# Cross-attention block with layer norm and quantised feed-forward over sixteen sequences

A Trainium2 kernel in raw Bass, and a series of changes to it. Each change is traced through the code, then its result is given.

The kernel runs three stages in turn: `keys_and_values` projects the context, `attention` normalises the input and applies cross-attention, and `feed_forward` normalises that result and applies two quantised layers. In `feed_forward` every engine runs its own stream over 16 sequences of `NF` = 16 tiles. For each tile `fc1` fills the four `g_bank` tensors, the Scalar and Vector engines sum them into `y`, form `th` and split the product into the HI and LO parts of `a`, and `fc2` accumulates into `acc`. `y`, `th` and `a` have two halves chosen by tile parity, and `x2` has two slots chosen by sequence parity. Counting semaphores raised on completion order the engines, and the next sequence's statistics, rows and transposes are slotted into the tiles of the current one.

## The inputs

The reference program's inputs, by name, type and shape:

~~~text
x: float32 [16, 512, 512]
ctx_1024: float32 [16, 77, 512]
mask_Bx1xSxS2_ik0: int32 [16, 1, 512, 77]
L0_xattn_w_q: float32 [512, 512]
L0_xattn_b_q: float32 [512]
L0_xattn_w_k: float32 [512, 512]
L0_xattn_b_k: float32 [512]
L0_xattn_w_v: float32 [512, 512]
L0_xattn_b_v: float32 [512]
L0_xattn_w_out: float32 [512, 512]
L0_xattn_b_out: float32 [512]
L0_ffn_ln_gamma: float32 [512]
L0_ffn_ln_beta: float32 [512]
L0_ffn_fc1_q: int32 [512, 2048]
L0_ffn_fc1_scales: float32 [4, 2048]
L0_ffn_fc1_bias: float32 [2048]
L0_ffn_fc2_q: int32 [2048, 512]
L0_ffn_fc2_scales: float32 [16, 512]
L0_ffn_fc2_bias: float32 [512]
~~~

## The kernel

This version passes the check below. Parts that the changes do not touch are left out, as marked.

~~~python
from contextlib import ExitStack
import concourse.bass as bass
from concourse import mybir
F32 = mybir.dt.float32
F32R = mybir.dt.float32r
I32 = mybir.dt.int32
ALU = mybir.AluOpType
ACT = mybir.ActivationFunctionType
AX = mybir.AxisListType
P = 128
HI, LO = 0, 1
PASSES = ((HI, HI), (HI, LO), (LO, HI))
BATCH, SEQ, DM = 16, 512, 512
KEYS = 77
HEADS, DK = 16, 32
FF = 2048
EPS = 1e-5
ZERO_POINT = 128.0
SCALE = float(DK) ** -0.5
MASKED = -1.0e30
TT = SEQ // P
KT = DM // P
HG = P // DK
GK = HG * KEYS
NF = FF // P
CUTS = (0, 103, 206, GK)
CTX = BATCH * KEYS
CHUNK_B = 4
CHUNK = CHUNK_B * KEYS
LAST = BATCH - 1
LOADS = 4
def value_pieces():
    out = []
    for t in range(3):
        for j in range(HG):
            a, b = max(CUTS[t], j * KEYS), min(CUTS[t + 1], (j + 1) * KEYS)
            if a < b:
                out.append((t, a - CUTS[t], a - j * KEYS, b - a, j))
    return out
def wait(eng, sem, value):
    if isinstance(value, int) and value <= 0:
        return
    eng.wait_ge(sem, value)
def by_parity(b, par):
    return b - par if par else b
def one(ap, b):
    return ap[b:b + 1] if isinstance(b, int) else ap[bass.ds(b, 1)]
def keys_and_values(nc, outer, ctxT, wT, b_k, b_v, k_dram, v_dram, w_q, w_o, k_diag, v_diag):
    ROWS = [(r, min(P, CTX - r)) for r in range(0, CTX, P)]
    NR = len(ROWS)
    NC = BATCH // CHUNK_B
    with ExitStack() as ctx:
        def sb(name, shape, dt=F32):
            return ctx.enter_context(nc.sbuf_tensor(name, shape, dt))
        def sem(name):
            return ctx.enter_context(nc.semaphore(name))
# ... lines 57 to 66 left out
        bank = [ctx.enter_context(nc.psum_tensor(f"kv_bank{i}", [P, 512], F32)) for i in range(4)]
# ... lines 68 to 80 left out
        NK = NC * KT
# ... lines 82 to 118 left out
        def _(pool):
            nc.gpsimd.memset(k_diag[:, :, :, :].bitcast(F32), 0.0)
            nc.gpsimd.memset(v_diag[:, :, :, :, :].bitcast(F32), 0.0)
        @block.scalar
        def _(act):
            def hi_w(i):
                act.wait_ge(w_in[i], 16)
                nc.scalar.activation(split_to[i][:, HI, :, :], raw[i % 2][:, :, :], ACT.Copy,
                                     scale=factor[i]).then_inc(w_hi, 1)
            def hi_ctx(c):
                act.wait_ge(c_in[c], 16)
# ... lines 130 to 192 left out
        def _(pe):
            for n in range(NK):
# ... lines 195 to 201 left out
                for i, (s, m) in enumerate(PASSES):
                    for k in range(KT):
                        mm = nc.tensor.matmul(bank[n % 4][:, 0:CHUNK], w_k[:, s, k, g * P:(g + 1) * P],
                                              ctx_s[:, m, k, c * CHUNK:(c + 1) * CHUNK],
                                              start=(i == 0 and k == 0), stop=(i == 2 and k == KT - 1))
                mm.then_inc(full, 1)
            pe.wait_ge(w_lo, 2)
            for r, (row, rows) in enumerate(ROWS):
# ... lines 210 to 213 left out
                for i, (s, m) in enumerate(PASSES):
                    for k in range(KT):
                        mm = nc.tensor.matmul(bank[(NK + r) % 4][0:rows, :], ctx_s[:, s, k, row:row + rows],
                                              w_v[:, m, k, :],
                                              start=(i == 0 and k == 0), stop=(i == 2 and k == KT - 1))
                mm.then_inc(full, 1)
def attention_order():
    work = [(f"Q{g}", 0) for g in range(KT)]
    tile = [(f"A{k}", b) for b in range(2) for k in range(KT)]
    for b in range(BATCH):
# ... lines 224 to 226 left out
        tile += [(f"T{g}{t}", b) for g in range(KT) for t in range(3)] + [(f"A{k}", b + 2) for k in range(KT)]
    work += [("O3", LAST - 1), ("V3", LAST)] + [(f"O{t}", LAST) for t in range(TT)]
    orders = {}
    for ring in (work, tile):
        orders.update({x: n for n, x in enumerate(x for x in ring if 0 <= x[1] < BATCH)})
    return orders
ORDER = attention_order()
PER_SEQ = {"Q": 12, "V": 12, "O": 12, "A": 16, "T": 16}
# ... lines 235 to 241 left out
def attention(nc, x, mask, b_q, b_o, ident_dram, k_dram, v_dram, x2_dram, w_q, w_o, k_diag, v_diag):
    with ExitStack() as ctx:
        def sb(name, shape, dt=F32):
            return ctx.enter_context(nc.sbuf_tensor(name, shape, dt))
        def sem(name):
            return ctx.enter_context(nc.semaphore(name))
# ... lines 248 to 271 left out
        score = ctx.enter_context(nc.psum_tensor("score", [P, TT, 512], F32))
        work = [ctx.enter_context(nc.psum_tensor(f"work{i}", [P, 512], F32)) for i in range(2)]
        tbank = [ctx.enter_context(nc.psum_tensor(f"tbank{i}", [P, 512], F32)) for i in range(2)]
# ... lines 275 to 288 left out
        def run(eng, start, body, end):
            start()
            body(0, 0)
            body(1, 1)
            with eng.Fori(1, BATCH // 2 - 1) as pair:
                body(pair * 2, 0)
                body(pair * 2 + 1, 1)
            body(BATCH - 2, 0)
            body(LAST, 1)
            end()
        def exists(b):
            return not isinstance(b, int) or 0 <= b < BATCH
        @block.sync
        def _(sp):
            def load_x(b):
                if exists(b):
                    if not (isinstance(b, int) and b == 0):
                        sp.wait_ge(t_full, ordinal("A3", b - 1) + 1)
                    sp.dma_start(x_sb[:, :, :], one(x, b).rearrange("o (t p) n -> (o p) t n", p=P)).then_inc(x_in, 16)
# ... lines 308 to 321 left out
            def load_v(b, par):
                if exists(b):
                    if not (isinstance(b, int) and b < 2):
                        sp.wait_ge(work_full, ordinal("V3", b - 2) + 1)
                    seqs = v_dram.rearrange("(b k) (m d) -> b k m d", k=KEYS, d=P)
# ... lines 327 to 342 left out
            def start():
                load_x(0)
                sp.dma_start(ident[:, :], ident_dram).then_inc(const_in, 16)
                sp.dma_start(bq_in[:, :], b_q).then_inc(const_in, 16)
                sp.dma_start(bo[:, :], b_o.partition_broadcast(P)).then_inc(const_in, 16)
                load_mask(0, 0)
                load_k(0, 0)
                load_x(1)
                load_k(1, 1)
                load_mask(1, 1)
                load_v(0, 0)
            def body(b, par):
                load_res(b - 1, 0)
                load_x(b + 2)
                load_res(b - 1, 1)
                load_res(b - 1, 2)
                load_k(b + 2, par)
                store_x2(b - 2, 3)
                load_v(b + 1, 1 - par)
                load_res(b - 1, 3)
                load_mask(b + 2, par)
                for t in range(3):
                    store_x2(b - 1, t)
            def end():
                store_x2(LAST - 1, 3)
                for t in range(TT):
                    load_res(LAST, t)
                for t in range(TT):
                    store_x2(LAST, t)
                for t in range(TT):
                    sp.wait_ge(x2_out[t], 16 * BATCH)
            run(sp, start, body, end)
        @block.gpsimd
        def _(pool):
            def finish_ln(b):
                if exists(b):
                    pool.wait_ge(var_done, b * 2 + 2)
                    wait(pool, xn_done, b * TT)
                    nc.gpsimd.tensor_tensor(rstd[:, :], var_eps[:, :], minus_half[:, :], ALU.pow).then_inc(rstd_done, 1)
                    pool.wait_ge(rstd_done, b + 1)
                    nc.gpsimd.tensor_tensor(shift[:, :], neg_mean[:, :], rstd[:, :], ALU.mult).then_inc(ln_done, 1)
# ... lines 384 to 393 left out
            def start():
                nc.gpsimd.memset(minus_half[:, :], -0.5).then_inc(half_set, 1)
                pool.wait_ge(half_set, 1)
                finish_ln(0)
                finish_ln(1)
                norm(0, 0)
                pool.wait_ge(const_in, 48)
            def body(b, par):
                norm(b, 1)
                add_bo(b - 1, 0)
                norm(b, 2)
                add_bo(b - 1, 1)
                norm(b, 3)
                finish_ln(b + 2)
                add_bo(b - 1, 2)
                norm(b + 1, 0)
                add_bo(b - 1, 3)
            def end():
                for t in range(TT):
                    add_bo(LAST, t)
            run(pool, start, body, end)
        @block.scalar
        def _(act):
            def make_xn(b, tiles):
                if exists(b):
                    act.wait_ge(ln_done, b + 1)
                    for t in tiles:
                        nc.scalar.activation(x_sb[:, t, :], x_sb[:, t, :], ACT.Identity,
                                             scale=rstd[:, t:t + 1], bias=shift[:, t:t + 1]).then_inc(xn_done, 1)
            def x_his(b, k):
                if exists(b):
                    act.wait_ge(t_full, ordinal(f"A{k}", b) + 1)
                    if k == 0 and exists(b - 1):
                        act.wait_ge(work_full, ordinal("Q3", b - 1) + 1)
                    nc.scalar.activation(xT[:, HI, k, :], tbank[bank_of(f"A{k}", b)][:, :],
# ... lines 429 to 445 left out
            def exps(b, g, t):
                if exists(b):
                    if t == 0:
                        act.wait_ge(peaked, b * KT + (g + 1))
                    for j in range(HG):
                        tile = prob[:, g, t, j * KEYS:(j + 1) * KEYS]
                        ins = nc.scalar.activation(tile, tile, ACT.Exp, scale=1.0,
                                                   bias=neg_peak[:, g, t * HG + j:t * HG + j + 1])
                    if t == TT - 1:
                        ins.then_inc(exp_done, 1)
            def a_his(b, par, g):
                if exists(b):
                    act.wait_ge(work_full, ordinal(f"V{g}", b) + 1)
                    if g == 0 and exists(b - 2):
                        act.wait_ge(work_full, ordinal("O3", b - 2) + 1)
                    nc.scalar.activation(aT[:, par, HI, g, :], work[bank_of(f"V{g}", b)][:, :],
                                         ACT.Copy).then_inc(a_hi, 1)
            def start():
                make_xn(0, range(TT))
                for k in range(KT):
                    x_his(0, k)
                act.wait_ge(bq_done, 1)
                for g in range(KT):
                    q_his(0, g)
                make_xn(1, range(TT))
                for t in range(TT):
                    exps(0, 0, t)
                for k in range(KT):
                    x_his(1, k)
                for t in range(TT):
                    exps(0, 1, t)
            def body(b, par):
                for g in range(KT):
                    eb, eg = (b, g + 2) if g < 2 else (b + 1, g - 2)
                    t_his(b, g, 0)
                    t_his(b, g, 1)
                    exps(eb, eg, 0)
                    exps(eb, eg, 1)
                    t_his(b, g, 2)
                    exps(eb, eg, 2)
                    q_his(b + 1, g)
                    if g == 2:
                        make_xn(b + 2, (0, 1))
                    exps(eb, eg, 3)
                    if g == 2:
                        make_xn(b + 2, (2, 3))
                    if g == 3:
                        for k in range(KT):
                            x_his(b + 2, k)
                    if g == 0:
                        a_his(b - 1, 1 - par, 3)
                    else:
                        a_his(b, par, g - 1)
            def end():
                a_his(LAST, 1, 3)
            run(act, start, body, end)
        @block.vector
        def _(dve):
            def token_stats(b, tiles):
                if exists(b):
                    if tiles[0] == 0:
                        dve.wait_ge(x_in, b * 16 + 16)
                        wait(dve, ln_done, b)
                    for t in tiles:
                        nc.vector.bn_stats(stats[:, t, :], x_sb[:, t, :]).then_inc(ln_own, 1)
# ... lines 511 to 540 left out
            def a_los(b, par, g):
                if exists(b):
                    dve.wait_ge(a_hi, b * KT + (g + 1))
                    nc.vector.tensor_tensor(aT[:, par, LO, g, :], work[bank_of(f"V{g}", b)][:, :],
                                            aT[:, par, HI, g, :].bitcast(F32), ALU.subtract).then_inc(work_free, 1)
# ... lines 546 to 576 left out
            def start():
                nc.vector.memset(carrier[:, 0:1], 0.0)
                token_stats(0, range(TT))
                layernorm(0)
                dve.wait_ge(const_in, 48)
                nc.vector.tensor_scalar(bq[:, :], bq_in[:, :], SCALE, None, ALU.mult).then_inc(bq_done, 1)
                make_bias(0, 0)
                for k in range(KT):
                    x_los(0, k)
                dve.wait_ge(bq_done, 1)
                q_los(0, 0)
                q_los(0, 1)
                mask_scores(0, 0, 0)
                q_los(0, 2)
                peaks(0, 0)
                mask_scores(0, 0, 1)
                q_los(0, 3)
                token_stats(1, range(TT))
                layernorm(1)
                peaks(0, 1)
                mask_scores(0, 0, 2)
                peaks(0, 2)
                for k in range(KT):
                    x_los(1, k)
                totals(0, 0)
                totals(0, 1)
            def body(b, par):
                for g in range(KT):
# ... lines 605 to 619 left out
                    if g == 0:
                        project(b - 2, 3)
                        make_bias(b + 1, 1 - par)
                        token_stats(b + 2, (0, 1))
                        totals(b, 2)
                        a_los(b - 1, 1 - par, 3)
                    else:
                        project(b - 1, g - 1)
                        if g == 1:
                            token_stats(b + 2, (2, 3))
                            totals(b, 3)
                            layernorm(b + 2)
# ... lines 632 to 637 left out
            def end():
                project(LAST - 1, 3)
                a_los(LAST, 1, 3)
                for t in range(TT):
                    project(LAST, t)
            run(dve, start, body, end)
        @block.tensor
        def _(pe):
# ... lines 646 to 660 left out
            def queries(b, g):
                if exists(b):
# ... lines 663 to 665 left out
                    for i, (s, m) in enumerate(PASSES):
                        for k in range(KT):
                            mm = nc.tensor.matmul(to[:, :], w_q[:, s, k, g * P:(g + 1) * P], xT[:, m, k, :],
                                                  start=(i == 0 and k == 0), stop=(i == 2 and k == KT - 1))
                    mm.then_inc(work_full, 1)
            def scores(b, par, g):
# ... lines 672 to 689 left out
            def weigh_values(b, par, g):
                if exists(b):
# ... lines 692 to 695 left out
                    for t in range(3):
                        n = CUTS[t + 1] - CUTS[t]
                        for i, (s, m) in enumerate(PASSES):
                            mm = nc.tensor.matmul(to[:, :], v_diag[0:n, par, t, s * KT + g, :],
                                                  pT[0:n, g % 2, m, t, :],
                                                  start=(t == 0 and i == 0), stop=(t == 2 and i == 2))
                    mm.then_inc(work_full, 1)
            def project(b, par, t):
                if exists(b):
# ... lines 705 to 707 left out
                    for i, (s, m) in enumerate(PASSES):
                        for g in range(KT):
                            mm = nc.tensor.matmul(to[:, :], aT[:, par, s, g, t * P:(t + 1) * P], w_o[:, m, g, :],
                                                  start=(i == 0 and g == 0), stop=(i == 2 and g == KT - 1))
                    mm.then_inc(work_full, 1)
            def start():
                pe.wait_ge(const_in, 48)
                for k in range(KT):
                    transpose_x(0, k)
                queries(0, 0)
                queries(0, 1)
                scores(0, 0, 0)
                queries(0, 2)
                scores(0, 0, 1)
                queries(0, 3)
                scores(0, 0, 2)
                for k in range(KT):
                    transpose_x(1, k)
            def body(b, par):
                for g in range(KT):
                    transpose_p(b, g, 0)
                    transpose_p(b, g, 1)
                    if g == 0:
                        scores(b, par, 3)
                    else:
                        scores(b + 1, 1 - par, g - 1)
                    transpose_p(b, g, 2)
                    queries(b + 1, g)
                    if g == 0:
                        project(b - 2, par, 3)
                        weigh_values(b - 1, 1 - par, 3)
                    else:
                        if g == 3:
                            transpose_x(b + 2, 0)
                            transpose_x(b + 2, 1)
                        project(b - 1, 1 - par, g - 1)
                        if g == 3:
                            transpose_x(b + 2, 2)
                            transpose_x(b + 2, 3)
                        weigh_values(b, par, g - 1)
            def end():
                project(LAST - 1, 0, 3)
                weigh_values(LAST, 1, 3)
                for t in range(TT):
                    project(LAST, 1, t)
            run(pe, start, body, end)
def feed_forward(nc, x2_dram, out, ident_dram, gamma, beta, q1, s1, b1, q2, s2, b2):
    with ExitStack() as ctx:
        def sb(name, shape, dt=F32):
            return ctx.enter_context(nc.sbuf_tensor(name, shape, dt))
        def sem(name):
            return ctx.enter_context(nc.semaphore(name))
# ... lines 760 to 773 left out
        h = sb("h", [P, TT, DM])
        h_f = sb("h_f", [P, 2, SEQ])
        stats, mv = sb("stats3", [P, TT, 6]), sb("mv3", [P, TT, 2])
        var_eps, rstds = sb("var_eps3", [P, 2, TT]), sb("rstds", [P, 2, TT])
        neg_mean, minus_half = sb("neg_mean3", [P, TT]), sb("minus_half3", [P, 2, TT])
        carrier = sb("carrier3", [P, 2])
        h_scale, h_shift = rstds[:, 1, :], sb("h_shift", [P, TT])
        u_scale, u_shift = sb("u_scale", [P, TT]), sb("u_shift", [P, TT])
        y = sb("y", [P, 2, SEQ])
        th = sb("th", [P, 2, SEQ])
        a = sb("a", [P, 2, 2, SEQ], F32R)
        acc = ctx.enter_context(nc.psum_tensor("acc", [P, TT, 512], F32))
        g_bank = [ctx.enter_context(nc.psum_tensor(f"g_bank{k}", [P, 512], F32)) for k in range(KT)]
        const_in, b2_done = sem("const_in3"), sem("b2_done")
        w_in = [sem(f"w_in3_{i}") for i in range(LOADS)]
        w1_done, q_f, w_f, w2_hi, w2_lo = (sem(n) for n in ("w1_done", "q_f", "w_f", "w2_hi", "w2_lo"))
        x2_in = [sem(f"x2_in{i}") for i in range(2)]
        out_kept = [sem(f"out_kept{i}") for i in range(2)]
        half_set, own, var_done, rstd_done, ln_done = (
            sem(n) for n in ("half_set3", "ln_own3", "var_done3", "rstd_done3", "ln_done3"))
        h_done, r_done, res_done = sem("h_done"), sem("r_done"), sem("res_done")
        h_full, h_scaled, h_hi, h_lo = sem("h_full"), sem("h_scaled"), sem("h_hi"), sem("h_lo")
        g_full, y_begun, added, th_done, a_done, a_hi, a_lo = (
            sem(n) for n in ("g_full", "y_begun", "added", "th_done", "a_done", "a_hi3", "a_lo3"))
        f2_done, acc_full, out_ready = sem("f2_done"), sem("acc_full"), sem("out_ready")
        block = ctx.enter_context(nc.Block())
        AHEAD = 2
        ADDS = KT - 1
        NEXT_STATS = {2: (0, 1), 3: (2, 3)}
        NEXT_ROWS = {4: (0, 1), 5: (2, 3)}
        NEXT_RES = {6: (0, 1), 7: (2, 3)}
        NEXT_H = {8: 0, 9: 1, 11: 2, 13: 3}
        def run(eng, start, body, end):
            start()
            body(0, 0)
            body(1, 1)
            with eng.Fori(1, BATCH // 2 - 1) as pair:
                body(pair * 2, 0)
                body(pair * 2 + 1, 1)
            body(BATCH - 2, 0)
            body(LAST, 1)
            end()
        def exists(b):
            return not isinstance(b, int) or 0 <= b < BATCH
        def first(b):
            return isinstance(b, int) and b == 0
        def back(b, f, steps):
            return (b, f - steps) if f >= steps else (b - 1, f - steps + NF)
        @block.sync
        def _(sp):
            def load_x2(b, par):
                if exists(b):
                    if exists(b - 2):
                        sp.wait_ge(out_kept[par], by_parity(b, par) * (8 * TT))
                    sp.dma_start(x2[:, par, :, :], one(x2_dram, b).rearrange("o (t p) n -> (o p) t n", p=P)
                                 ).then_inc(x2_in[par], 16)
            def store(b, par):
                if exists(b):
                    for t in range(TT):
                        sp.wait_ge(out_ready, b * TT + (t + 1))
# ... lines 834 to 843 left out
            def start():
                load_x2(0, 0)
                load_w(0)
                for to, of in ((ident, ident_dram), (gam, gamma), (bet, beta), (b1_col, b1)):
                    sp.dma_start(to[:, :], of).then_inc(const_in, 16)
                sp.dma_start(s1_col[:, :, :], s1).then_inc(const_in, 16)
                load_w(1)
                sp.dma_start(b2_half[:, :], b2.partition_broadcast(P)).then_inc(const_in, 16)
                load_w(2)
                load_x2(1, 1)
                for f in range(3, NF):
                    load_w(f)
            def body(b, par):
                if not first(b):
                    store(b - 1, 1 - par)
                    load_x2(b + 1, 1 - par)
            def end():
                store(LAST, 1)
                for i in range(2):
                    sp.wait_ge(out_kept[i], 8 * TT * BATCH)
            run(sp, start, body, end)
        @block.gpsimd
        def _(pool):
            def residual(b, par):
                if exists(b):
                    for t in range(TT):
                        pool.wait_ge(r_done, b * TT + (t + 1))
                        nc.gpsimd.tensor_tensor(x2[:, par, t, :], x2[:, par, t, :], b2_half[:, :],
                                                ALU.add).then_inc(res_done, 1)
            def finish_ln(b):
                if exists(b):
                    pool.wait_ge(var_done, b * 3 + 3)
                    wait(pool, r_done, b * TT)
                    nc.gpsimd.tensor_tensor(rstds[:, :, :], var_eps[:, :, :], minus_half[:, :, :],
                                            ALU.pow).then_inc(rstd_done, 1)
                    pool.wait_ge(rstd_done, b + 1)
                    nc.gpsimd.tensor_tensor(h_shift[:, :], neg_mean[:, :], h_scale, ALU.mult).then_inc(ln_done, 1)
                    nc.gpsimd.tensor_tensor(u_shift[:, :], neg_mean[:, :], rstds[:, 0, :], ALU.mult).then_inc(ln_done, 1)
                    nc.gpsimd.tensor_scalar(u_scale[:, :], rstds[:, 0, :], 1.0, None, ALU.add).then_inc(ln_done, 1)
            def dequantise(f):
                cols = slice(f * P, (f + 1) * P)
                pool.wait_ge(w_in[f % LOADS], 48 * (f // LOADS + 1))
                nc.gpsimd.tensor_scalar(w1[:, :, cols], w1_codes[:, :, cols], -ZERO_POINT, None,
                                        ALU.add).then_inc(w1_done, 1)
                w = w2_f[:, LO, f, :]
                nc.gpsimd.tensor_scalar(w, w2_codes[:, LO, f, :], -ZERO_POINT, None, ALU.add).then_inc(q_f, 1)
                pool.wait_ge(q_f, f + 1)
                nc.gpsimd.tensor_tensor(w, w, w2_f[:, HI, f, :], ALU.mult).then_inc(w_f, 1)
            def h_los(b, par):
                if exists(b):
                    for k in range(KT):
                        pool.wait_ge(h_hi, b * KT + (k + 1))
                        nc.gpsimd.tensor_tensor(hT[par][:, LO, k, :], h_f[:, k % 2, :],
                                                hT[par][:, HI, k, :].bitcast(F32), ALU.subtract).then_inc(h_lo, 1)
            def start():
                nc.gpsimd.memset(minus_half[:, :, :], -0.5).then_inc(half_set, 1)
                pool.wait_ge(half_set, 1)
                finish_ln(0)
                dequantise(0)
                h_los(0, 0)
                dequantise(1)
                pool.wait_ge(b2_done, 1)
            def body(b, par):
                if first(b):
                    for f in range(AHEAD, 2 * AHEAD):
                        dequantise(f)
                    residual(0, 0)
                    for f in range(2 * AHEAD, NF):
                        dequantise(f)
                        if f == 8:
                            finish_ln(1)
                else:
                    finish_ln(b + 1)
                residual(b + 1, 1 - par)
                h_los(b + 1, 1 - par)
            run(pool, start, body, lambda: None)
        @block.scalar
        def _(act):
            def make_h(b, par, tiles):
                if exists(b):
                    if tiles[0] == 0:
                        act.wait_ge(ln_done, b * 3 + 3)
                        if exists(b - 1):
                            act.wait_ge(h_full, b * KT)
                    for t in tiles:
                        nc.scalar.activation(h[:, t, :], x2[:, par, t, :], ACT.Identity,
                                             scale=rstds[:, 1, t:t + 1], bias=h_shift[:, t:t + 1]).then_inc(h_done, 1)
            def make_r(b, par, tiles):
                if exists(b):
                    for t in tiles:
                        act.wait_ge(h_done, b * TT + (t + 1))
                        nc.scalar.activation(x2[:, par, t, :], x2[:, par, t, :], ACT.Identity,
                                             scale=u_scale[:, t:t + 1], bias=u_shift[:, t:t + 1]).then_inc(r_done, 1)
            def h_his(b, par, k):
                if exists(b):
                    act.wait_ge(h_full, b * KT + (k + 1))
                    wait(act, h_lo, b * KT + (k - 1))
                    nc.scalar.activation(h_f[:, k % 2, :], g_bank[k][:, :], ACT.Identity,
                                         scale=gam[:, k:k + 1], bias=bet[:, k:k + 1]).then_inc(h_scaled, 1)
                    act.wait_ge(h_scaled, b * KT + (k + 1))
                    if k == 0 and exists(b - 2):
                        act.wait_ge(g_full, (b - 1) * (NF * KT))
                    nc.scalar.activation(hT[par][:, HI, k, :], h_f[:, k % 2, :], ACT.Copy).then_inc(h_hi, 1)
            def split_w(f):
                act.wait_ge(w_f, f + 1)
                nc.scalar.activation(w2[:, HI, f, :], w2_f[:, LO, f, :], ACT.Copy,
                                     scale=0.25).then_inc(w2_hi, 1)
            def begin(b, f):
                n = b * NF + f
                act.wait_ge(g_full, n * KT + 1)
                wait(act, a_lo, n - 1)
                nc.scalar.activation(y[:, f % 2, :], g_bank[0][:, :], ACT.Identity, scale=s1_col[:, 0, f:f + 1],
                                     bias=b1_col[:, f:f + 1]).then_inc(y_begun, 1)
            def tanh(b, f):
                n = b * NF + f
                act.wait_ge(added, (n + 1) * ADDS)
                nc.scalar.activation(th[:, f % 2, :], y[:, f % 2, :], ACT.Tanh, scale=0.5).then_inc(th_done, 1)
            def a_his(b, f):
                if exists(b):
                    n = b * NF + f
                    act.wait_ge(a_done, n + 1)
                    wait(act, f2_done, n - 1)
                    nc.scalar.activation(a[:, f % 2, HI, :], y[:, f % 2, :], ACT.Copy).then_inc(a_hi, 1)
            def start():
                act.wait_ge(const_in, 96)
                make_h(0, 0, range(TT))
                split_w(0)
                for k in range(KT):
                    h_his(0, 0, k)
                split_w(1)
                make_r(0, 0, range(TT))
            def body(b, par):
                for f in range(NF):
                    if f - 1 in NEXT_H:
                        h_his(b + 1, 1 - par, NEXT_H[f - 1])
                    begin(b, f)
                    a_his(*back(b, f, 1))
                    if first(b) and f + AHEAD < NF:
                        split_w(f + AHEAD)
                    if f in NEXT_ROWS:
                        make_h(b + 1, 1 - par, NEXT_ROWS[f])
                    if f in NEXT_RES:
                        make_r(b + 1, 1 - par, NEXT_RES[f])
                    tanh(b, f)
            def end():
                a_his(LAST, NF - 1)
            run(act, start, body, end)
        @block.vector
        def _(dve):
            def token_stats(b, par, tiles):
                if exists(b):
                    if tiles[0] == 0:
                        dve.wait_ge(x2_in[par], by_parity(b, par) * 8 + 16)
                        wait(dve, ln_done, b * 3)
                    for t in tiles:
                        nc.vector.bn_stats(stats[:, t, :], x2[:, par, t, :]).then_inc(own, 1)
            def layernorms(b):
                if exists(b):
                    dve.wait_ge(own, b * 8 + 4)
                    nc.vector.tensor_copy(carrier[:, 1:2], carrier[:, 0:1])
                    for t in range(TT):
                        nc.vector.bn_aggr(mv[:, t, :], stats[:, t, :]).then_inc(own, 1)
                    mean, var = mv[:, :, 0], mv[:, :, 1]
                    dve.wait_ge(own, b * 8 + 8)
                    nc.vector.tensor_scalar(var_eps[:, 0, :], var, EPS, None, ALU.add).then_inc(var_done, 1)
                    nc.vector.tensor_scalar(var_eps[:, 1, :], var, 1.0 + EPS, EPS * EPS,
                                            ALU.mult, ALU.add).then_inc(var_done, 1)
                    nc.vector.tensor_scalar(neg_mean[:, :], mean, -1.0, None, ALU.mult).then_inc(var_done, 1)
            def split_w(f):
                dve.wait_ge(w2_hi, f + 1)
                nc.vector.scalar_tensor_tensor(out=w2[:, LO, f, :], in0=w2_f[:, LO, f, :], scalar=0.25,
                                               in1=w2[:, HI, f, :].bitcast(F32),
                                               op0=ALU.mult, op1=ALU.subtract).then_inc(w2_lo, 1)
            def add_group(b, f, k):
                n = b * NF + f
                dve.wait_ge(g_full, n * KT + (k + 1))
                if k == 1:
                    dve.wait_ge(y_begun, n + 1)
                else:
                    dve.wait_ge(added, n * ADDS + (k - 1))
                nc.vector.scalar_tensor_tensor(out=y[:, f % 2, :], in0=g_bank[k][:, :], scalar=s1_col[:, k, f:f + 1],
                                               in1=y[:, f % 2, :], op0=ALU.mult, op1=ALU.add).then_inc(added, 1)
            def activate(b, f):
                if exists(b):
                    dve.wait_ge(th_done, b * NF + (f + 1))
                    nc.vector.scalar_tensor_tensor(out=y[:, f % 2, :], in0=th[:, f % 2, :], scalar=1.0,
                                                   in1=y[:, f % 2, :], op0=ALU.add, op1=ALU.mult).then_inc(a_done, 1)
            def a_los(b, f):
                if exists(b):
                    dve.wait_ge(a_hi, b * NF + (f + 1))
                    nc.vector.tensor_tensor(a[:, f % 2, LO, :], y[:, f % 2, :], a[:, f % 2, HI, :].bitcast(F32),
                                            ALU.subtract).then_inc(a_lo, 1)
            def outputs(b, par, tiles):
                if exists(b):
                    for t in tiles:
                        if t < TT - 1:
                            dve.wait_ge(acc_full, b * (TT - 1) + (t + 1))
                        else:
                            dve.wait_ge(f2_done, b * NF + NF)
                        dve.wait_ge(res_done, b * TT + (t + 1))
                        nc.vector.tensor_tensor(x2[:, par, t, :], acc[:, t, :], x2[:, par, t, :],
                                                ALU.add).then_inc(out_ready, 1)
            def start():
                nc.vector.memset(carrier[:, 0:1], 0.0)
                dve.wait_ge(const_in, 96)
                token_stats(0, 0, range(TT))
                layernorms(0)
                nc.vector.tensor_scalar(b2_half[:, :], b2_half[:, :], 0.5, None, ALU.mult).then_inc(b2_done, 1)
                split_w(0)
                split_w(1)
            def body(b, par):
                for f in range(NF):
                    activate(*back(b, f, 1))
                    if f == 2:
                        outputs(b - 1, 1 - par, (0, 1))
                    add_group(b, f, 1)
                    a_los(*back(b, f, 1))
                    if f == 2:
                        outputs(b - 1, 1 - par, (2, 3))
                    add_group(b, f, 2)
                    if first(b) and f + AHEAD < NF:
                        split_w(f + AHEAD)
                    add_group(b, f, 3)
                    if f in NEXT_STATS:
                        token_stats(b + 1, 1 - par, NEXT_STATS[f])
                    if f == max(NEXT_STATS):
                        layernorms(b + 1)
            def end():
                activate(LAST, NF - 1)
                a_los(LAST, NF - 1)
                outputs(LAST, 1, range(TT))
            run(dve, start, body, end)
        @block.tensor
        def _(pe):
            def transpose_h(b, k):
                if exists(b):
                    if k == 0:
                        pe.wait_ge(h_done, b * TT + TT)
                    for t in range(TT):
                        mm = nc.tensor.transpose(g_bank[k][:, t * P:(t + 1) * P], h[:, t, k * P:(k + 1) * P],
                                                 ident[:, :])
                    mm.then_inc(h_full, 1)
            def group_used(b, f, k):
                if k == 0:
                    wait(pe, y_begun, b * NF + (f + 1))
                else:
                    wait(pe, added, (b * NF + f) * ADDS + k)
            def fc1(b, par, f):
                if f == 0:
                    pe.wait_ge(h_lo, b * KT + KT)
                if first(b):
                    pe.wait_ge(w1_done, f + 1)
                for k in range(KT):
                    group_used(*back(b, f, 1), k)
                    if f and NEXT_H.get(f - 1) == k and exists(b + 1):
                        pe.wait_ge(h_scaled, (b + 1) * KT + (k + 1))
                    for part in (HI, LO):
                        mm = nc.tensor.matmul(g_bank[k][:, :], w1[:, k, f * P:(f + 1) * P], hT[par][:, part, k, :],
                                              start=(part == HI), stop=(part == LO))
                    mm.then_inc(g_full, 1)
            def fc2(b, f):
                if not exists(b):
                    return
                n = b * NF + f
                pe.wait_ge(a_lo, n + 1)
                if first(b):
                    pe.wait_ge(w2_lo, f + 1)
                for t in range(TT):
                    if f == 0 and exists(b - 1):
                        pe.wait_ge(out_ready, b * TT + (t - 3))
                    for i, (s, m) in enumerate(PASSES):
                        mm = nc.tensor.matmul(acc[:, t, :], a[:, f % 2, s, t * P:(t + 1) * P], w2[:, m, f, :],
                                              start=(f == 0 and i == 0), stop=(f == NF - 1 and i == 2))
                    if f == NF - 1 and t < TT - 1:
                        mm.then_inc(acc_full, 1)
                mm.then_inc(f2_done, 1)
            def start():
                pe.wait_ge(const_in, 96)
                for k in range(KT):
                    transpose_h(0, k)
            def body(b, par):
                for f in range(NF):
                    fc1(b, par, f)
                    fc2(*back(b, f, 2))
                    if f in NEXT_H and exists(b + 1):
                        group_used(b, f, NEXT_H[f])
                        transpose_h(b + 1, NEXT_H[f])
            def end():
                fc2(LAST, NF - 2)
                fc2(LAST, NF - 1)
            run(pe, start, body, end)
def xattn_ffn(nc, x, ctxT, mask, wqT, b_q, wkT, b_k, wvT, b_v, woT, b_o, ident, gamma, beta, q1, s1, b1, q2, s2, b2,
              out):
    k_dram = nc.dram_tensor("k_kept_dram", (BATCH, P, 2, KT, KEYS), F32R, kind="Internal").ap()
    v_dram = nc.dram_tensor("v_kept_dram", (CTX, 2 * DM), F32R, kind="Internal").ap()
    x2_dram = nc.dram_tensor("x2_kept_dram", (BATCH, SEQ, DM), F32, kind="Internal").ap()
    with ExitStack() as ctx:
        w_q = ctx.enter_context(nc.sbuf_tensor("w_q", [P, 2, KT, DM], F32R))
        w_o = ctx.enter_context(nc.sbuf_tensor("w_o", [P, 2, KT, DM], F32R))
        k_diag = ctx.enter_context(nc.sbuf_tensor("k_diag", [P, 2, 2 * KT, GK], F32R))
        v_diag = ctx.enter_context(nc.sbuf_tensor("v_diag", [P, 2, 3, 2 * KT, P], F32R))
        keys_and_values(nc, ctx, ctxT, (wkT, wvT, wqT, woT), b_k, b_v, k_dram, v_dram, w_q, w_o, k_diag, v_diag)
        attention(nc, x, mask, b_q, b_o, ident, k_dram, v_dram, x2_dram, w_q, w_o, k_diag, v_diag)
    feed_forward(nc, x2_dram, out, ident, gamma, beta, q1, s1, b1, q2, s2, b2)
def kernel(x, ctx_1024, mask_Bx1xSxS2_ik0, L0_xattn_w_q, L0_xattn_b_q, L0_xattn_w_k, L0_xattn_b_k, L0_xattn_w_v,
           L0_xattn_b_v, L0_xattn_w_out, L0_xattn_b_out, L0_ffn_ln_gamma, L0_ffn_ln_beta, L0_ffn_fc1_q,
           L0_ffn_fc1_scales, L0_ffn_fc1_bias, L0_ffn_fc2_q, L0_ffn_fc2_scales, L0_ffn_fc2_bias):
    import numpy as np
    import concourse.bacc as bacc
    from concourse.bass_utils import run_bass_kernel_spmd
    def column(v):
        return np.asarray(v).reshape(-1, P).T
    arrays = {
        "x": x,
        "ctxT": np.asarray(ctx_1024).reshape(CTX, DM).T,
# ... lines 1159 to 1179 left out
    for name, a in arrays.items():
        a = np.ascontiguousarray(a)
        given[f"in_{name}"] = a
        args.append(nc.dram_tensor(f"in_{name}", a.shape, mybir.dt.from_np(a.dtype), kind="ExternalInput").ap())
    out = nc.dram_tensor("out_x", (BATCH, SEQ, DM), F32, kind="ExternalOutput").ap()
# ... lines 1185 to 1187 left out
~~~

## The check

Each version is built for the chip and then run in the instruction-level simulator with its race detector on. The run must end, and the outputs must be finite and agree with the reference within bounds. A version can fail by a data race (a PSUM bank conflict among them), a semaphore race, a deadlock, NaN or inf, wrong values, a read of memory that it has not written, or a refusal by the build. The simulator fills memory that was never written with NaN and refuses most reads of bytes that still belong to an earlier tile.

## Change 1, to the kernel above

~~~diff
--- before.py
+++ after.py
@@ -910,7 +910,7 @@
                     residual(0, 0)
                     for f in range(2 * AHEAD, NF):
                         dequantise(f)
-                        if f == 8:
+                        if f == AHEAD + min(NEXT_ROWS):
                             finish_ln(1)
                 else:
                     finish_ln(b + 1)
~~~

The change makes the GpSimd engine call `finish_ln(1)` after `dequantise(AHEAD + min(NEXT_ROWS))`, that is after tile 6 instead of tile 8. Two things are to be checked: whether `var_done` can reach 6 with only the weight tiles up to 6 dequantised, and whether every read of the first sequence's `rstds`, `h_shift`, `u_shift` and `u_scale` is complete before `finish_ln(1)` overwrites them.

`NEXT_ROWS` starts at 4, so `AHEAD + min(NEXT_ROWS)` is 6. `finish_ln(1)` waits for `var_done` at 6: `layernorms(0)` gives 3 and `layernorms(1)`, in the Vector engine's tile 3, gives 3 more. Ahead of it stand `split_w(5)`, which needs `w_f` at 6 by way of `w2_hi`, the additions of tile 3, which need `w1_done` at 4, and `a_los(0, 2)`, which needs `fc2(0, 0)` and `w2_lo` at 1. The highest weight tile used is 5, and `dequantise(5)` precedes the call. `load_x2(1, 1)` has no wait and stands before `load_w(3)`. The wait can be met.

`make_h` reads `rstds` and `h_shift`; `make_r` reads `u_scale` and `u_shift` after waiting on `h_done` for its row. `wait(pool, r_done, b * TT)` asks for 4, and `make_r(0, 0, range(TT))` gives exactly 4, each on completion. The second sequence cannot add to that count, because its `make_h` needs `ln_done` at 6, which `finish_ln(1)` itself supplies. `make_h(0, ...)` already waited for `ln_done` at 3, so GpSimd's own reads are complete too.

Verdict: it passes the check.

Result: the version passed the check.

## Change 2, to the kernel above

~~~diff
--- before.py
+++ after.py
@@ -1053,14 +1053,18 @@
                 split_w(1)
             def body(b, par):
                 for f in range(NF):
+                    if f == 2:
+                        outputs(b - 1, 1 - par, (2,))
+                    add_group(b, f, 1)
+                    if f == 2:
+                        outputs(b - 1, 1 - par, (3,))
                     activate(*back(b, f, 1))
-                    if f == 2:
-                        outputs(b - 1, 1 - par, (0, 1))
-                    add_group(b, f, 1)
+                    add_group(b, f, 2)
+                    if f == 1:
+                        outputs(b - 1, 1 - par, (0,))
                     a_los(*back(b, f, 1))
-                    if f == 2:
-                        outputs(b - 1, 1 - par, (2, 3))
-                    add_group(b, f, 2)
+                    if f == 1:
+                        outputs(b - 1, 1 - par, (1,))
                     if first(b) and f + AHEAD < NF:
                         split_w(f + AHEAD)
                     add_group(b, f, 3)
~~~

The change reorders the Vector engine's feed-forward loop so that `add_group(b, f, 1)` precedes `activate` for the previous tile, and spreads the four `outputs` calls over `f == 1` and `f == 2`. Two things are to be checked: whether each `outputs` wait on `acc_full` or `f2_done` can be met where it now stands, and whether `begin` overwrites a half of `y` only after `a_los` has read it.

`fc2(b - 1, NF - 1)` is issued in the tensor engine's tile 1 of sequence `b`. It waits for `a_lo` at 16b, supplied by `a_los` in the Vector engine's tile 0, and the `out_ready` wait applies only to `f == 0`. The `fc1` ahead of it waits only on tile 0's `begin` and three additions. It raises `acc_full` to 3b and `f2_done` to 16b. Rows 0 and 1 are output in tile 1, rows 2 and 3 in tile 2. Row 3 stands behind `add_group(b, 2, 1)`, whose `fc1` group precedes `fc2(b, 0)`, the tensor engine's only waiter on these `out_ready` counts. `res_done` comes from a `residual` at least one sequence earlier. Each wait has a source.

`begin` for tile n writes `y[:, n % 2, :]` after `a_lo` reaches n - 1, so `a_los` of tile n - 2, the last reader of that half, is complete. That `a_los` stands in Vector tile n - 1, ahead of the moved `add_group`, which needs `begin`. On the Scalar engine `begin` precedes `a_his`, and `tanh` of tile n - 1 precedes both, so `activate` and `a_los` follow without a circle.

Verdict: it passes the check.

Result: the version passed the check.

## Change 3, on top of change 2

~~~diff
--- before.py
+++ after.py
@@ -799,10 +799,11 @@
         block = ctx.enter_context(nc.Block())
         AHEAD = 2
         ADDS = KT - 1
-        NEXT_STATS = {2: (0, 1), 3: (2, 3)}
-        NEXT_ROWS = {4: (0, 1), 5: (2, 3)}
-        NEXT_RES = {6: (0, 1), 7: (2, 3)}
-        NEXT_H = {8: 0, 9: 1, 11: 2, 13: 3}
+        NEXT_STATS = {4: 0, 5: 1, 6: 2, 7: 3}
+        NEXT_ROWS = {8: (0, 1), 9: (2, 3)}
+        NEXT_H = {10: 0, 11: 1, 12: 2, 13: 3}
+        NEXT_RES = {12: (0, 1), 13: (2, 3)}
+        H_EARLY = (0, 1)
         def run(eng, start, body, end):
             start()
             body(0, 0)
@@ -910,12 +911,12 @@
                     residual(0, 0)
                     for f in range(2 * AHEAD, NF):
                         dequantise(f)
-                        if f == 8:
+                        if f == AHEAD + min(NEXT_ROWS):
                             finish_ln(1)
                 else:
                     finish_ln(b + 1)
+                h_los(b + 1, 1 - par)
                 residual(b + 1, 1 - par)
-                h_los(b + 1, 1 - par)
             run(pool, start, body, lambda: None)
         @block.scalar
         def _(act):
@@ -974,18 +975,21 @@
                 make_r(0, 0, range(TT))
             def body(b, par):
                 for f in range(NF):
-                    if f - 1 in NEXT_H:
+                    if f - 1 in NEXT_H and NEXT_H[f - 1] not in H_EARLY:
                         h_his(b + 1, 1 - par, NEXT_H[f - 1])
                     begin(b, f)
+                    tanh(*back(b, f, 1))
                     a_his(*back(b, f, 1))
+                    if f in NEXT_H and NEXT_H[f] in H_EARLY:
+                        h_his(b + 1, 1 - par, NEXT_H[f])
                     if first(b) and f + AHEAD < NF:
                         split_w(f + AHEAD)
                     if f in NEXT_ROWS:
                         make_h(b + 1, 1 - par, NEXT_ROWS[f])
                     if f in NEXT_RES:
                         make_r(b + 1, 1 - par, NEXT_RES[f])
-                    tanh(b, f)
             def end():
+                tanh(LAST, NF - 1)
                 a_his(LAST, NF - 1)
             run(act, start, body, end)
         @block.vector
@@ -1069,7 +1073,7 @@
                         split_w(f + AHEAD)
                     add_group(b, f, 3)
                     if f in NEXT_STATS:
-                        token_stats(b + 1, 1 - par, NEXT_STATS[f])
+                        token_stats(b + 1, 1 - par, (NEXT_STATS[f],))
                     if f == max(NEXT_STATS):
                         layernorms(b + 1)
             def end():
@@ -1121,6 +1125,10 @@
                     if f == NF - 1 and t < TT - 1:
                         mm.then_inc(acc_full, 1)
                 mm.then_inc(f2_done, 1)
+            def next_h(b, f):
+                if exists(b + 1):
+                    group_used(b, f, NEXT_H[f])
+                    transpose_h(b + 1, NEXT_H[f])
             def start():
                 pe.wait_ge(const_in, 96)
                 for k in range(KT):
@@ -1128,10 +1136,11 @@
             def body(b, par):
                 for f in range(NF):
                     fc1(b, par, f)
+                    if f in NEXT_H and NEXT_H[f] in H_EARLY:
+                        next_h(b, f)
                     fc2(*back(b, f, 2))
-                    if f in NEXT_H and exists(b + 1):
-                        group_used(b, f, NEXT_H[f])
-                        transpose_h(b + 1, NEXT_H[f])
+                    if f in NEXT_H and NEXT_H[f] not in H_EARLY:
+                        next_h(b, f)
             def end():
                 fc2(LAST, NF - 2)
                 fc2(LAST, NF - 1)
~~~

The change moves the next sequence's layer-norm, row and transpose work to later tiles, does two transposes before `fc2`, and issues `tanh` one tile late through `back`. Two things are to be checked: whether `fc1` rewrites each `g_bank` only after `h_his` has read the transpose there, and whether the first `tanh` call reads written `y` and leaves `th_done` matching the counts in `activate`.

With the new `NEXT_H`, the transposes for k = 0 to 3 enter `g_bank` in tiles 10, 11, 12 and 13. `fc1` in tiles 11 to 14 finds `NEXT_H.get(f - 1) == k` and waits for `h_scaled` at 4(b + 1) + k + 1. The activation in `h_his` that reads `g_bank[k]` raises that count on completion, so the bank is rewritten only after the read.

In `body(0, 0)` the Scalar engine issues `begin(0, 0)` and then `tanh(*back(b, f, 1))`. `back(0, 0, 1)` returns (-1, 15), and this `tanh` has no `exists` test. Then `n` is -1 and the wait on `added` is for `(n + 1) * ADDS` = 0, which holds at once. The activation reads `y[:, 1, :]`. So far `y` can have been written in half 0 alone, by `begin(0, 0)` and the additions of tile 0; half 1 is first written by `begin(0, 1)`, one tile later on the same queue. The read takes bytes never written as `y`.

The call also raises `th_done` once too often, so `activate(0, 0)` could pass before `tanh(0, 0)`. That `activate` follows an `add_group` needing `begin(0, 1)`, so the bad read is met first.

Verdict: it reads memory that it has not written, or goes out of bounds.

Result: the version read memory that it had not written, or went out of bounds.

~~~text
RuntimeError: Attempt to read data for sbuf tensor y (id: 75) accessed memory that's potentially conflicting with
  - aT (line 245, 
~~~

## Change 4, on top of change 2

This one passes the check and is taken as given; later changes start from it.

~~~diff
--- before.py
+++ after.py
@@ -799,10 +799,11 @@
         block = ctx.enter_context(nc.Block())
         AHEAD = 2
         ADDS = KT - 1
-        NEXT_STATS = {2: (0, 1), 3: (2, 3)}
-        NEXT_ROWS = {4: (0, 1), 5: (2, 3)}
-        NEXT_RES = {6: (0, 1), 7: (2, 3)}
-        NEXT_H = {8: 0, 9: 1, 11: 2, 13: 3}
+        NEXT_STATS = {4: 0, 5: 1, 6: 2, 7: 3}
+        NEXT_ROWS = {8: (0, 1), 9: (2, 3)}
+        NEXT_H = {10: 0, 11: 1, 12: 2, 13: 3}
+        NEXT_RES = {12: (0, 1), 13: (2, 3)}
+        H_EARLY = (0, 1)
         def run(eng, start, body, end):
             start()
             body(0, 0)
@@ -910,12 +911,12 @@
                     residual(0, 0)
                     for f in range(2 * AHEAD, NF):
                         dequantise(f)
-                        if f == 8:
+                        if f == AHEAD + min(NEXT_ROWS):
                             finish_ln(1)
                 else:
                     finish_ln(b + 1)
+                h_los(b + 1, 1 - par)
                 residual(b + 1, 1 - par)
-                h_los(b + 1, 1 - par)
             run(pool, start, body, lambda: None)
         @block.scalar
         def _(act):
@@ -955,9 +956,9 @@
                 nc.scalar.activation(y[:, f % 2, :], g_bank[0][:, :], ACT.Identity, scale=s1_col[:, 0, f:f + 1],
                                      bias=b1_col[:, f:f + 1]).then_inc(y_begun, 1)
             def tanh(b, f):
-                n = b * NF + f
-                act.wait_ge(added, (n + 1) * ADDS)
-                nc.scalar.activation(th[:, f % 2, :], y[:, f % 2, :], ACT.Tanh, scale=0.5).then_inc(th_done, 1)
+                if exists(b):
+                    act.wait_ge(added, (b * NF + (f + 1)) * ADDS)
+                    nc.scalar.activation(th[:, f % 2, :], y[:, f % 2, :], ACT.Tanh, scale=0.5).then_inc(th_done, 1)
             def a_his(b, f):
                 if exists(b):
                     n = b * NF + f
@@ -974,18 +975,21 @@
                 make_r(0, 0, range(TT))
             def body(b, par):
                 for f in range(NF):
-                    if f - 1 in NEXT_H:
+                    if f - 1 in NEXT_H and NEXT_H[f - 1] not in H_EARLY:
                         h_his(b + 1, 1 - par, NEXT_H[f - 1])
                     begin(b, f)
+                    tanh(*back(b, f, 1))
                     a_his(*back(b, f, 1))
+                    if f in NEXT_H and NEXT_H[f] in H_EARLY:
+                        h_his(b + 1, 1 - par, NEXT_H[f])
                     if first(b) and f + AHEAD < NF:
                         split_w(f + AHEAD)
                     if f in NEXT_ROWS:
                         make_h(b + 1, 1 - par, NEXT_ROWS[f])
                     if f in NEXT_RES:
                         make_r(b + 1, 1 - par, NEXT_RES[f])
-                    tanh(b, f)
             def end():
+                tanh(LAST, NF - 1)
                 a_his(LAST, NF - 1)
             run(act, start, body, end)
         @block.vector
@@ -1069,7 +1073,7 @@
                         split_w(f + AHEAD)
                     add_group(b, f, 3)
                     if f in NEXT_STATS:
-                        token_stats(b + 1, 1 - par, NEXT_STATS[f])
+                        token_stats(b + 1, 1 - par, (NEXT_STATS[f],))
                     if f == max(NEXT_STATS):
                         layernorms(b + 1)
             def end():
@@ -1121,6 +1125,10 @@
                     if f == NF - 1 and t < TT - 1:
                         mm.then_inc(acc_full, 1)
                 mm.then_inc(f2_done, 1)
+            def next_h(b, f):
+                if exists(b + 1):
+                    group_used(b, f, NEXT_H[f])
+                    transpose_h(b + 1, NEXT_H[f])
             def start():
                 pe.wait_ge(const_in, 96)
                 for k in range(KT):
@@ -1128,10 +1136,11 @@
             def body(b, par):
                 for f in range(NF):
                     fc1(b, par, f)
+                    if f in NEXT_H and NEXT_H[f] in H_EARLY:
+                        next_h(b, f)
                     fc2(*back(b, f, 2))
-                    if f in NEXT_H and exists(b + 1):
-                        group_used(b, f, NEXT_H[f])
-                        transpose_h(b + 1, NEXT_H[f])
+                    if f in NEXT_H and NEXT_H[f] not in H_EARLY:
+                        next_h(b, f)
             def end():
                 fc2(LAST, NF - 2)
                 fc2(LAST, NF - 1)
~~~

## Change 5, on top of change 4

~~~diff
--- before.py
+++ after.py
@@ -1057,18 +1057,14 @@
                 split_w(1)
             def body(b, par):
                 for f in range(NF):
+                    activate(*back(b, f, 1))
                     if f == 2:
-                        outputs(b - 1, 1 - par, (2,))
+                        outputs(b - 1, 1 - par, (0, 1))
                     add_group(b, f, 1)
+                    a_los(*back(b, f, 1))
                     if f == 2:
-                        outputs(b - 1, 1 - par, (3,))
-                    activate(*back(b, f, 1))
+                        outputs(b - 1, 1 - par, (2, 3))
                     add_group(b, f, 2)
-                    if f == 1:
-                        outputs(b - 1, 1 - par, (0,))
-                    a_los(*back(b, f, 1))
-                    if f == 1:
-                        outputs(b - 1, 1 - par, (1,))
                     if first(b) and f + AHEAD < NF:
                         split_w(f + AHEAD)
                     add_group(b, f, 3)
~~~

The change returns the Vector engine's feed-forward loop to `activate` first, with both `outputs` calls at `f == 2`, while `tanh` stays one tile late. Two things are to be checked: whether `th_done` for the previous tile can arrive before any `add_group` of the current tile has run, and whether `outputs` raises `out_ready` without depending on the `fc2(b, 0)` that waits for it.

Vector tile n now opens with `activate` of tile n - 1, waiting for `th_done` at n. The `tanh` that supplies it follows `begin` of tile n on the Scalar queue. `begin` needs `g_full` at 4n + 1, from an `fc1` group that waits for `y_begun` at n, in tile 0 also for `h_lo`, in the first sequence for `w1_done`, and in tile 11 for `h_scaled`, raised in Scalar tile 10. It also needs `a_lo` at n - 1, from `a_los` in Vector tile n - 1. `tanh` itself needs `added` at 3n, completed in Vector tile n - 1. No addition of tile n is involved, so the count arrives.

`outputs` waits on `acc_full` up to 3b and on `f2_done` at 16b. Both come from `fc2(b - 1, NF - 1)` in the tensor engine's tile 1, which needs `a_lo` at 16b and has no `out_ready` wait. Rows 2 and 3 stand behind `add_group(b, 2, 1)`, fed by an `fc1` issued before `fc2(b, 0)`, and behind `a_los(b, 1)`. The matching `a_his` waits for `f2_done` at 16b, again the previous sequence's last tile. So `out_ready` reaches 4b independently of `fc2(b, 0)`.

Verdict: it passes the check.

Result: the version passed the check.
